# Finer start-up casts with a clamped first ELU, regrouped A products, slower weight-job pacing, and a split final output row block

A Trainium2 kernel in raw Bass for eight cores, reviewed for correctness before it was run.

## The reference

~~~python
import numpy as np
import jax
import jax.numpy as jnp
def _softmax(x, axis=-1):
    return jax.nn.softmax(x, axis=axis)
def _gelu(x):
    return jax.nn.gelu(x, approximate=True)
def _silu(x):
    return jax.nn.silu(x)
def _sigmoid(x):
    return jax.nn.sigmoid(x)
def _layernorm(x, axis=-1, eps=1e-5):
    m = jnp.mean(x, axis=axis, keepdims=True)
    v = jnp.var(x, axis=axis, keepdims=True)
    return (x - m) / jnp.sqrt(v + eps)
def _scatter_add(tgt, idx, src, axis=0):
    return tgt.at[idx].add(src)
def _segment_sum(src, seg, n):
    return jax.ops.segment_sum(src, seg, n)
kernel_name = 'mk_seq_postln_d1_jaxref_1024_2afbf0'
def setup_inputs(seed: int = 0):
    np.random.seed(seed)
    _w = jnp.asarray
    def _L0_attn_setup():
        import jax, jax.numpy as jnp
        import numpy as np
        EPS = 1e-06
        N_HEADS = 16
        def elu_feature_map(x):
            return jax.nn.elu(x) + 1.0
        key = jax.random.key(seed)
        ks = jax.random.split(key, 5)
        B, S, D = (4, 4096, 1024)
        scale = 1.0 / np.sqrt(D)
        x = jax.random.normal(ks[0], (B, S, D), dtype=jnp.float32)
        Wq = jax.random.normal(ks[1], (D, D), dtype=jnp.float32) * scale
        Wk = jax.random.normal(ks[2], (D, D), dtype=jnp.float32) * scale
        Wv = jax.random.normal(ks[3], (D, D), dtype=jnp.float32) * scale
        Wo = jax.random.normal(ks[4], (D, D), dtype=jnp.float32) * scale
        return {'x': x, 'Wq': Wq, 'Wk': Wk, 'Wv': Wv, 'Wo': Wo}
    _L0_attn_in = _L0_attn_setup()
    def _L0_ffn_setup():
        import jax, jax.numpy as jnp
        import numpy as np
        DIM = 1024
        HIDDEN = 3072
        SCALE = 1.0 / 127.0
        def _dequant(w_int, dtype):
            return w_int.astype(dtype) * jnp.asarray(SCALE, dtype)
        key = jax.random.key(seed)
        k_x, k_g, k_u, k_d = jax.random.split(key, 4)
        x = jax.random.normal(k_x, (4, 2048, DIM), dtype=jnp.float32)
        w_gate = jax.random.randint(k_g, (HIDDEN, DIM), -127, 128, dtype=jnp.int32)
        w_up = jax.random.randint(k_u, (HIDDEN, DIM), -127, 128, dtype=jnp.int32)
        w_down = jax.random.randint(k_d, (DIM, HIDDEN), -127, 128, dtype=jnp.int32)
        return {'x': x, 'w_gate': w_gate, 'w_up': w_up, 'w_down': w_down}
    _L0_ffn_in = _L0_ffn_setup()
    _d = {
        "L0_attn_x": _L0_attn_in["x"],
        "L0_attn_Wq": _L0_attn_in["Wq"],
        "L0_attn_Wk": _L0_attn_in["Wk"],
        "L0_attn_Wv": _L0_attn_in["Wv"],
        "L0_attn_Wo": _L0_attn_in["Wo"],
        "L0_ffn_w_gate": _L0_ffn_in["w_gate"],
        "L0_ffn_w_up": _L0_ffn_in["w_up"],
        "L0_ffn_w_down": _L0_ffn_in["w_down"],
    }
    _x0 = _d["L0_attn_x"]
    _d["L0_attn_x"] = jax.random.normal(jax.random.fold_in(jax.random.key(seed), 1), (16, 2048, 1024), dtype=_x0.dtype)
    del _x0
    return _d
def reference(L0_attn_x, L0_attn_Wq, L0_attn_Wk, L0_attn_Wv, L0_attn_Wo, L0_ffn_w_gate, L0_ffn_w_up, L0_ffn_w_down):
    def _L0_attn_ref(x, Wq, Wk, Wv, Wo):
        import jax, jax.numpy as jnp
        import numpy as np
        EPS = 1e-06
        N_HEADS = 16
        def elu_feature_map(x):
            return jax.nn.elu(x) + 1.0
        B, S, D = x.shape
        H = N_HEADS
        hd = D // H
        q = (x @ Wq.T).reshape(B, S, H, hd)
        k = (x @ Wk.T).reshape(B, S, H, hd)
        v = (x @ Wv.T).reshape(B, S, H, hd)
        q = elu_feature_map(q)
        k = elu_feature_map(k)
        KV = jnp.einsum('bshd,bshe->bhde', k, v)
        out = jnp.einsum('bshd,bhde->bshe', q, KV)
        k_sum = k.sum(axis=1)
        z = jnp.einsum('bshd,bhd->bsh', q, k_sum)[..., None]
        out = out / (z + EPS)
        out = out.reshape(B, S, D)
        return out @ Wo.T
    def _L0_ffn_ref(x, w_gate, w_up, w_down):
        import jax, jax.numpy as jnp
        import numpy as np
        DIM = 1024
        HIDDEN = 3072
        SCALE = 1.0 / 127.0
        def _dequant(w_int, dtype):
            return w_int.astype(dtype) * jnp.asarray(SCALE, dtype)
        wg = _dequant(w_gate, x.dtype)
        wu = _dequant(w_up, x.dtype)
        wd = _dequant(w_down, x.dtype)
        gate = jnp.einsum('bsd,hd->bsh', x, wg)
        up = jnp.einsum('bsd,hd->bsh', x, wu)
        h = jax.nn.silu(gate) * up
        return jnp.einsum('bsh,dh->bsd', h, wd)
    x = L0_attn_x
    x = _layernorm(x + _L0_attn_ref(x, L0_attn_Wq, L0_attn_Wk, L0_attn_Wv, L0_attn_Wo), axis=-1)
    x = _layernorm(x + _L0_ffn_ref(x, L0_ffn_w_gate, L0_ffn_w_up, L0_ffn_w_down), axis=-1)
    return x
~~~

## The kernel before

This version passed the check below.

Parts that the change does not touch are left out, as marked.

~~~python
import contextlib
import numpy as np
import concourse.bass as bass
import concourse.mybir as mybir
from concourse.bass_utils import run_bass_kernel_spmd
F32 = mybir.dt.float32
BF16 = mybir.dt.bfloat16
I32 = mybir.dt.int32
AF = mybir.ActivationFunctionType
ALU = mybir.AluOpType
NCORES = 8
SEQ = 2048
NSEQ = 2
D = 1024
NJ = 8
H = 16
HD = 64
FF = 3072
NM = 24
TOKENS = NSEQ * SEQ
TILE = 512
NT = TOKENS // TILE
TPS = SEQ // TILE
CPT = TILE // 128
NCH = SEQ // 128
NP = NJ // 2
INV127 = 1.0 / 127.0
EPS_ATTN = 1e-6
EPS_LN = 1e-5
SB0 = 2176
NLN = 6
NSTG = 3
NORM_STEPS = 4
JOB_GU = NJ
JOB_WD = NJ + 2 * NM
def jobs_in(t):
    return {2: 9, 3: 9, 4: 10, 5: 6, 6: 6, 7: 7}[t]
def tensor_order():
    o = [("H", t, 4 * h + c) for h in range(2) for t in (0, 1) for c in range(CPT)]
    for t in (0, 1):
        o += [("V", t, c) for c in range(CPT)]
    for t in (0, 1):
        o += [("Q", t, c) for c in range(CPT)]
    for t in range(2, NT):
        for c in range(CPT):
            o.append(("K", t, c))
            if t == TPS:
                o.append(("A", 0, c))
        for c in range(CPT):
            o.append(("V", t, c))
        if t <= TPS:
            for c in range(CPT):
                o.append(("Q", t, c))
                if t == TPS - 1 and c == 2:
                    o.append(("S", 0, 0))
                if t == TPS:
                    o.append(("A", 0, 4 + c))
    o += [("O", 0, 0), ("Q", 5, 0), ("Q", 5, 1), ("A", 1, 0), ("O", 0, 1), ("A", 1, 1),
          ("Q", 5, 2), ("A", 1, 2), ("Q", 5, 3), ("A", 1, 3), ("O", 0, 2), ("A", 1, 4),
          ("Q", 6, 0), ("A", 1, 5), ("Q", 6, 1), ("A", 1, 6), ("O", 0, 3), ("A", 1, 7),
          ("Q", 6, 2), ("S", 1, 0), ("Q", 6, 3)]
    o += [("Q", 7, c) for c in range(CPT)]
    for t in range(NT):
        for m in range(NM):
            o.append(("G", t, m))
        if t + 1 < NT:
            o += [("O", t + 1, 0), ("D", t, 0), ("O", t + 1, 1), ("D", t, 1),
                  ("O", t + 1, 2), ("O", t + 1, 3), ("D", t, 2), ("D", t, 3)]
        else:
            o += [("D", t, c) for c in range(CPT)]
    return o
def bank_places():
    place, used, last = {}, [0] * 4, -1
# ... lines 74 to 101 left out
def build_program():
    nc = bass.Bass("TRN2", target_bir_lowering=False,
                   detect_race_conditions=False, dynamic_dma_scratch_size=2048)
    x_hbm = nc.dram_tensor("x", [TOKENS, D], F32, kind="ExternalInput")
    xt_hbm = nc.dram_tensor("xt", [NT, 4, 128, D], F32, kind="ExternalInput")
    w_imgs = {n: nc.dram_tensor(n, [NJ, 128, D], F32, kind="ExternalInput")
              for n in ("wq", "wk", "wv", "wo")}
    wi_imgs = {n: nc.dram_tensor(n, [NM, 128, D], I32, kind="ExternalInput")
               for n in ("wgi", "wui", "wdi")}
    out_hbm = nc.dram_tensor("out", [TOKENS, D], F32, kind="ExternalOutput")
    scr_gu = nc.dram_tensor("scr_gu", [NM, 128, 2 * D], BF16)
    scr_q = nc.dram_tensor("scr_q", [NT * CPT, 128, D], BF16)
# ... lines 114 to 116 left out
    with contextlib.ExitStack() as ctx:
        E = ctx.enter_context
# ... lines 119 to 131 left out
        wq = at("wq_sb", 96, [128, NJ, D], BF16)
        wd = at("wd_sb", 64, [128, NM, D], BF16)
        wo = at("wo_sb", 112, [128, NJ, D], BF16)
        wgu = at("wgu", 112, [128, 4, 2 * D], BF16)
        xT = at("xT", 128, [128, 3, NJ, TILE], BF16)
        h_fm = at("h_fm", 128, [128, NM, TILE], BF16)
        xt_stage = at("xt_stage", 152, [128, 2, D], F32)
        x_f32 = at("x_f32", 152, [128, 2, D], F32)
        v_tm = at("v_tm", 160, [128, 4, D], BF16)
        ln1T = at("ln1T", 160, [128, NJ, TILE], BF16)
        q_stage = at("q_stage", 168, [128, CPT, D], BF16)
        outb = at("outb", 168, [128, 2, D], F32)
        wst = at("wst", 176, [128, NSTG, D], F32)
        wbf = at("wbf", 188, [128, NSTG, D], BF16)
        texp = at("texp", 194, [128, 3, D], BF16)
        z_f32 = at("z_f32", 200, [128, 2, H], F32)
        ksum_all = at("ksum_all", 204, [128, NSEQ, D], BF16)
        kvt_bd = at("kvt_bd", 208, [128, NJ, 128], BF16)
        ksum = at("ksum", 210, [128, D], F32)
        ksum_bf = at("ksum_bf", 214, [128, D], BF16)
        silu_b = at("silu_b", 218, [128, 2, TILE], BF16)
        stats = at("stats", 220, [128, 4, 16], F32)
        consts = at("consts", 220.5, [128, 4], F32)
        ones = at("ones", 220.625, [128, 128], BF16)
        a_mat = (a_mat0, a_mat1)
        wst_i = wst[:].bitcast(I32)
        ps = [E(nc.psum_tensor(f"ps{i}", [128, D], F32)) for i in range(4)]
        def S(name):
            return E(nc.semaphore(name))
        pair_done = [S(f"pair_done{i}") for i in range(4)]
        pair_free = [S(f"pair_free{i}") for i in range(4)]
        pe_kv = S("pe_kv")
        dve_const, dve_xt, dve_w, dve_min = S("dve_const"), S("dve_xt"), S("dve_w"), S("dve_min")
        dve_kvt, dve_norm, dve_qn = S("dve_kvt"), S("dve_norm"), S("dve_qn")
        dve_bn, dve_var, dve_ln = S("dve_bn"), S("dve_var"), S("dve_ln")
        act_xt, act_exp, act_silu = S("act_xt"), S("act_exp"), S("act_silu")
        pool_ks, pool_ksb, pool_w = S("pool_ks"), S("pool_ksb"), S("pool_w")
        pool_rstd = S("pool_rstd")
        pool_xt, pool_w3 = S("pool_xt"), S("pool_w3")
        d_xe = [S(f"d_xe{i}") for i in range(4)]
        d_xt = [S(f"d_xt{i}") for i in range(2)]
        d_w = [S(f"d_w{i}") for i in range(8)]
        d_wst = [S(f"d_wst{i}") for i in range(NSTG)]
        d_wbf = [S(f"d_wbf{i}") for i in range(NSTG)]
# ... lines 176 to 179 left out
        d_lt = [S(f"d_lt{i}") for i in range(2)]
        d_out = [S(f"d_out{i}") for i in range(2)]
        d_gu = [S(f"d_gu{i}") for i in range(4)]
        def done(kind, t, i):
            p, n = place[kind, t, i]
            return pair_done[p], n + 1
        def freed(kind, t, i):
            p, n = place[kind, t, i]
            return pair_free[p], n + 1
        def bank_pair(kind, t, i):
            return ps[place[kind, t, i][0]]
        kv_ps = ps[3]
        def xt_place(t, s):
            if t in (0, 2, 3):
                return xt_early[:, s, :], d_xe[s], 16 * (1, 0, 2, 3)[t]
            if t == 1 and s >= 2:
                return wst[:, s - 2, :], d_wst[s - 2], 16
            return xt_stage[:, s % 2, :], d_xt[s % 2], 16 * (1 if t == 1 else 2 * (t - TPS) + s // 2 + 2)
        def wst_loads(n):
            return n // NSTG + 1 + (1 if n % NSTG < 2 else 0)
        def w_cast(n):
            if n < 4:
                return dve_w, n + 1
            return (pool_w3, n - 3) if n < 16 else (dve_w, 4 + n - 15)
        def w_slab(n):
            h, jj = divmod(n % 8, 4)
            return (wk, wv, wq)[n // 8][:, 2 * jj:2 * jj + 2, h * 512:(h + 1) * 512]
        def w_staged(n):
            return w_stage[:, n % 8, :].rearrange("p (a b) -> p a b", a=2)
        def xt_cast(t, s):
            if t == 0:
                return act_xt, s + 1
            return (pool_xt, s + 1) if t == 1 else (dve_xt, 4 * (t - 2) + s + 1)
        def sync_program(e):
            def load_xt(t, s):
                buf, sem, value = xt_place(t, s)
                if t in (2, 3):
                    e.wait_ge(*xt_cast(2 * (t - 2), s))
                elif t == TPS and s < 2:
                    e.wait_ge(*xt_cast(1, s))
                elif t >= TPS:
                    e.wait_ge(*(xt_cast(t, s - 2) if s >= 2 else xt_cast(t - 1, s + 2)))
                e.dma_start(buf, xt_hbm[t, s]).then_inc(sem, 16)
            def load_w(n):
                if n >= 8:
                    e.wait_ge(*w_cast(n - 8))
                img = w_imgs[("wk", "wv", "wq")[n // 8]]
                e.dma_start(w_stage[:, n % 8, :], img[n % 8]).then_inc(d_w[n % 8], 16)
            def job(n):
                r = n % NSTG
                if n < JOB_WD + NM:
                    if n >= NSTG:
                        e.wait_ge(pool_w, n - NSTG + 1)
                    elif n < 2:
                        e.wait_ge(*xt_cast(1, 2 + n))
                    if n < JOB_GU:
                        e.dma_start(wst[:, r, :], w_imgs["wo"][n]).then_inc(d_wst[r], 16)
# ... lines 237 to 249 left out
            def load_q(t, c):
                if t:
                    e.wait_ge(d_qt[c], 16 * t)
                else:
                    e.wait_ge(*w_cast(23))
                e.wait_ge(d_qst[c], 16 * (t + 1))
                e.dma_start(q_ld[:, c, :], scr_q[CPT * t + c]).then_inc(d_ql[c], 16)
# ... lines 257 to 262 left out
            def load_x(t, c):
                n = 2 * t + c // 2
                if n:
                    pt, pc = (t, c - 2) if c >= 2 else (t - 1, c + 2)
                    e.wait_ge(dve_ln, ln_no["O", pt, pc] + 1)
                else:
                    e.wait_ge(*xt_cast(NT - 1, 3))
                tok0 = t * TILE + c * 128
                e.dma_start(x_f32[:, c % 2, :], x_hbm[tok0:tok0 + 128, :]).then_inc(d_x[c % 2], 16)
            def transpose_ln1(t, c):
                n = 2 * t + c // 2
                e.wait_ge(dve_ln, ln_no["O", t, c] + 1)
                if t:
                    e.wait_ge(*done("G", t - 1, NM - 1))
                else:
                    e.wait_ge(pe_kv, NSEQ * NCH)
                if n:
                    e.wait_ge(d_lt[c % 2], 16 * n)
                e.dma_start(ln1T[:, :, c * 128:(c + 1) * 128], ln1_bf[:, ln_slot[t, c], :],
                            transpose=True).then_inc(d_lt[c % 2], 16)
            def load_slab(t, m):
# ... lines 284 to 286 left out
                if t or m >= 4:
                    e.wait_ge(*(done("G", t, m - 4) if m >= 4 else done("G", t - 1, NM - 4 + m)))
                else:
                    e.wait_ge(*done("A", 1, NJ - 1))
                e.dma_start(wgu[:, m % 4, :], scr_gu[m]).then_inc(d_gu[m % 4], 16)
            def store_out(t, c):
                e.wait_ge(dve_ln, ln_no["D", t, c] + 1)
                tok0 = t * TILE + c * 128
                e.dma_start(out_hbm[tok0:tok0 + 128, :], outb[:, c % 2, :]).then_inc(d_out[c % 2], 16)
            for s in range(4):
                load_xt(0, s)
                load_w(s)
            for s in range(4):
                load_xt(1, s)
            for n in range(4, 24):
                load_w(n)
# ... lines 303 to 346 left out
                job(n + k)
            n += 3
            for t in range(NT):
                for m in range(NM):
                    if m + 4 < NM:
                        load_slab(t, m + 4)
                    if t == 0 and n < JOB_WD + NM:
                        job(n)
                        n += 1
                    if t and m == 0:
                        store_out(t - 1, 2)
                    if t and m == 2:
                        store_out(t - 1, 3)
                    if t + 1 < NT and m in (3, 4):
                        load_x(t + 1, m - 3)
                    if t + 1 < NT and m % 5 == 0 and m:
                        transpose_q(t + 1, m // 5 - 1)
                    if t + 2 < NT and m % 5 == 2 and m > 5:
                        load_q(t + 2, m // 5 - 1)
                if t + 1 < NT:
# ... lines 367 to 371 left out
                    transpose_ln1(t + 1, 1)
                    load_x(t + 1, 3)
                    store_out(t, 1)
                    transpose_ln1(t + 1, 2)
                    transpose_ln1(t + 1, 3)
                else:
                    for c in range(CPT):
                        store_out(t, c)
            e.wait_ge(d_out[0], 16 * 2 * NT)
            e.wait_ge(d_out[1], 16 * 2 * NT)
        def tensor_program(e):
            def claim(kind, t, i):
                p, n = place[kind, t, i]
                if n:
                    e.wait_ge(pair_free[p], n)
                if p == 3 and (kind, t) != ("V", 0):
                    e.wait_ge(dve_kvt, 4)
                return ps[p], pair_done[p]
            def project(kind, t, c, w):
                out, sem = claim(kind, t, c)
                for j in range(NJ):
                    if kind == "K" and c == 0 and j % 2 == 0:
                        e.wait_ge(*xt_cast(t, j // 2))
                    for hl in range(2):
                        mm = e.matmul(out[:, hl * 512:(hl + 1) * 512],
                                      xT[:, t % 3, j, c * 128:(c + 1) * 128],
                                      w[:, j, hl * 512:(hl + 1) * 512],
                                      start=(j == 0), stop=(j == NJ - 1))
                mm.then_inc(sem, 1)
            def k_group(t, c):
                project("K", t, c, wk)
            def v_group(t, c):
                project("V", t, c, wv)
            def q_group(t, c):
                if (t, c) == (0, 0):
                    e.wait_ge(*w_cast(23))
                project("Q", t, c, wq)
            def kv(t, c):
                n = CPT * t + c
                e.wait_ge(*freed("K", t, c))
                e.wait_ge(*freed("V", t, c))
                if n == 0:
                    e.wait_ge(*freed("V", 0, 3))
                elif n == NCH:
                    e.wait_ge(dve_kvt, 2)
                for i in range(NJ):
                    mm = e.matmul(kv_ps[:, i * 128:(i + 1) * 128],
                                  v_tm[:, n % 4, i * 128:(i + 1) * 128],
                                  k_tm[:, n % 8, i * 128:(i + 1) * 128],
                                  start=(n % NCH == 0 and i % 4 == 0), stop=(n % NCH == NCH - 1),
                                  skip_group_check=True)
                mm.then_inc(pe_kv, 1)
            def s_group(s):
                out, sem = claim("S", s, 0)
                e.wait_ge(pool_ksb, s + 1)
                e.wait_ge(dve_const, 1)
                for hl in range(2):
                    hs = slice(hl * 512, (hl + 1) * 512)
                    mm = e.matmul(out[:, hs], ones[:], ksum_bf[:, hs], start=True, stop=True)
                mm.then_inc(sem, 1)
            def a_group(s, i):
                out, sem = claim("A", s, i)
                e.wait_ge(dve_kvt, 2 * (s + 1))
                e.wait_ge(pool_w, NJ)
                for hl in range(2):
                    mm = e.matmul(out[:, hl * 512:(hl + 1) * 512], kvt_bd[:, i, :],
                                  wo[:, i, hl * 512:(hl + 1) * 512], start=True, stop=True)
                mm.then_inc(sem, 1)
            def o_group(t, c):
                s = t // TPS
                out, sem = claim("O", t, c)
                e.wait_ge(d_qt[c], 16 * (t + 1))
                e.wait_ge(*freed("A", s, NJ - 1))
                e.wait_ge(*freed("A", s, NJ - 2))
                for i in range(NJ):
                    for hl in range(2):
                        mm = e.matmul(out[:, hl * 512:(hl + 1) * 512],
                                      q_fm[:, i, c * 128:(c + 1) * 128],
                                      a_mat[s][:, i, hl * 512:(hl + 1) * 512],
                                      start=(i == 0), stop=(i == NJ - 1))
                mm.then_inc(sem, 1)
            def gu_group(t, m):
                out, sem = claim("G", t, m)
                if m == 0:
                    for r in range(2):
                        e.wait_ge(d_lt[r], 16 * 2 * (t + 1))
                e.wait_ge(d_gu[m % 4], 16 * (6 * t + m // 4 + 1))
                for gi in range(2):
                    for j in range(NJ):
                        mm = e.matmul(out[:, gi * 512:(gi + 1) * 512],
                                      wgu[:, m % 4, gi * D + j * 128:gi * D + (j + 1) * 128],
                                      ln1T[:, j, :], start=(j == 0), stop=(j == NJ - 1))
                mm.then_inc(sem, 1)
            def d_group(t, c):
                out, sem = claim("D", t, c)
                if t == 0 and c == 0:
                    e.wait_ge(pool_w, JOB_WD + NM)
                for m in range(NM):
                    if c == 0 and m >= NM - 4:
                        e.wait_ge(*freed("G", t, m))
                    for hl in range(2):
                        mm = e.matmul(out[:, hl * 512:(hl + 1) * 512],
                                      h_fm[:, m, c * 128:(c + 1) * 128],
                                      wd[:, m, hl * 512:(hl + 1) * 512],
                                      start=(m == 0), stop=(m == NM - 1))
                mm.then_inc(sem, 1)
            def head_mm(t, h, c, j):
                return e.matmul(ps[c][:, t * 512:(t + 1) * 512],
                                xT[:, t, j, c * 128:(c + 1) * 128],
                                wk[:, j, h * 512:(h + 1) * 512],
                                start=(j == 0), stop=(j == NJ - 1))
            for t, h in ((0, 0), (1, 0), (0, 1)):
                for j in range(NJ):
                    if j % 2 == 0:
                        if h == 0:
                            e.wait_ge(*xt_cast(t, j // 2))
                        if t == 0:
                            e.wait_ge(*w_cast(4 * h + j // 2))
                    for c in range(CPT):
                        if h and j == 0:
                            e.wait_ge(*freed("H", t, c))
                        mm = head_mm(t, h, c, j)
                        if j == NJ - 1:
                            mm.then_inc(pair_done[c], 1)
            for c in range(CPT):
                e.wait_ge(*freed("H", 1, c))
                for j in range(NJ):
                    mm = head_mm(1, 1, c, j)
                mm.then_inc(pair_done[c], 1)
            for hl in range(2):
                for c in range(CPT):
                    if hl == 0:
                        out, sem = claim("V", 0, c)
                    else:
                        out, sem = ps[c], pair_done[c]
                    for j in range(NJ):
                        if c == 0 and j % 2 == 0:
                            e.wait_ge(*w_cast(8 + 4 * hl + j // 2))
                        mm = e.matmul(out[:, hl * 512:(hl + 1) * 512],
                                      xT[:, 0, j, c * 128:(c + 1) * 128],
                                      wv[:, j, hl * 512:(hl + 1) * 512],
                                      start=(j == 0), stop=(j == NJ - 1))
                    if hl:
                        mm.then_inc(sem, 1)
            for c in range(CPT):
                v_group(1, c)
# ... lines 518 to 520 left out
                elif c == 2:
                    kv(1, 0)
                    kv(1, 1)
                else:
                    kv(1, 2)
            for c in range(CPT):
# ... lines 527 to 530 left out
                q_group(1, c)
            for t in range(2, NT):
                for c in range(CPT):
                    k_group(t, c)
                    if t > TPS + 1 and c == 0:
                        kv(t - 1, 3)
                    if t == TPS:
                        a_group(0, c)
                for c in range(CPT):
                    v_group(t, c)
                    if c:
                        kv(t, c - 1)
                if t <= TPS:
                    for c in range(CPT):
                        q_group(t, c)
                        if c == 0:
                            kv(t, 3)
                        if t == TPS - 1 and c == 2:
                            s_group(0)
                        if t == TPS:
                            a_group(0, 4 + c)
            o_group(0, 0)
            kv(7, 3)
            q_group(5, 0)
            q_group(5, 1)
            a_group(1, 0)
            o_group(0, 1)
            a_group(1, 1)
            q_group(5, 2)
            a_group(1, 2)
            q_group(5, 3)
            a_group(1, 3)
            o_group(0, 2)
            a_group(1, 4)
            q_group(6, 0)
            a_group(1, 5)
# ... lines 567 to 575 left out
            for t in range(NT):
                for m in range(NM):
                    gu_group(t, m)
                if t + 1 < NT:
# ... lines 580 to 582 left out
                    d_group(t, 1)
                    o_group(t + 1, 2)
                    o_group(t + 1, 3)
                    d_group(t, 2)
                    d_group(t, 3)
                else:
                    for c in range(CPT):
                        d_group(t, c)
        def vector_program(e):
            def cast_xt(t, s):
                buf, sem, value = xt_place(t, s)
                e.wait_ge(sem, value)
                if t >= 3:
                    e.wait_ge(*done("Q", t - 3, 3))
                e.tensor_copy(xT[:, t % 3, 2 * s:2 * s + 2, :].rearrange("p a b -> p (a b)"),
                              buf).then_inc(dve_xt, 1)
            def cast_w(n):
                e.wait_ge(d_w[n % 8], 16 * (n // 8 + 1))
                e.tensor_copy(w_slab(n), w_staged(n)).then_inc(dve_w, 1)
            def elu_fin(kind, t, i, out, cols=slice(0, D)):
                n = kq_no[kind, t, i]
                p, u = place[kind, t, i]
                te = texp[:, n % 3, 0:cols.stop - cols.start]
                e.wait_ge(act_exp, n + 1)
                e.tensor_scalar_min(te, te, 1.0).then_inc(dve_min, 1)
                e.wait_ge(dve_min, n + 1)
                e.scalar_tensor_tensor(out, ps[p][:, cols], 0.0, te,
                                       ALU.max, ALU.add).then_inc(pair_free[p], 1)
            def k_half_fin(t, h, c):
                elu_fin("H", t, 4 * h + c, k_tm[:, CPT * t + c, h * 512:(h + 1) * 512],
                        slice(t * 512, (t + 1) * 512))
            def k_fin(t, c):
                n = CPT * t + c
# ... lines 616 to 632 left out
            def normalise(t, c, step):
# ... lines 634 to 636 left out
                if step == 0:
                    e.wait_ge(d_ql[c], 16 * (t + 1))
                    e.wait_ge(*freed("S", t // TPS, 0))
                    e.tensor_tensor(prod[:], q, ksum_all[:, t // TPS, :], ALU.mult
                                    ).then_inc(dve_norm, 1)
                elif step == 1:
                    e.wait_ge(dve_norm, n + 1)
                    e.tensor_reduce(z, prod[:].rearrange("p (h d) -> p h d", h=H),
                                    mybir.AxisListType.X, ALU.add).then_inc(dve_norm, 1)
                elif step == 2:
                    e.wait_ge(dve_norm, n + 2)
# ... lines 648 to 655 left out
            def layer_norm(n, src, out):
                st = stats[:, n % 4, :]
                e.bn_stats(st[:, 0:6], src[:, 0:512]).then_inc(dve_bn, 1)
                e.bn_stats(st[:, 6:12], src[:, 512:1024]).then_inc(dve_bn, 1)
                e.wait_ge(dve_bn, 3 * n + 2)
                e.bn_aggr(st[:, 12:14], st[:, 0:12]).then_inc(dve_bn, 1)
                e.wait_ge(dve_bn, 3 * n + 3)
                e.tensor_scalar_add(st[:, 14:15], st[:, 13:14], EPS_LN).then_inc(dve_var, 1)
                e.wait_ge(pool_rstd, n + 1)
                e.tensor_scalar(out, src, st[:, 12:13], st[:, 15:16],
                                ALU.subtract, ALU.mult).then_inc(dve_ln, 1)
            def out_fin(t, c):
                p, u = place["O", t, c]
                x = x_f32[:, c % 2, :]
                e.wait_ge(d_x[c % 2], 16 * (2 * t + c // 2 + 1))
                e.wait_ge(pair_done[p], u + 1)
                e.scalar_tensor_tensor(x, ps[p][:], 1.0, x, ALU.mult, ALU.add
                                       ).then_inc(pair_free[p], 1)
                e.wait_ge(pair_free[p], u + 1)
                layer_norm(ln_no["O", t, c], x, ln1_bf[:, ln_slot[t, c], :])
            def down_fin(t, c):
                p, u = place["D", t, c]
                y = outb[:, c % 2, :]
                k = 2 * t + c // 2
                if k:
                    e.wait_ge(d_out[c % 2], 16 * k)
                else:
                    for r in range(CPT):
                        e.wait_ge(d_qst[r], 16 * NT)
                e.wait_ge(pair_done[p], u + 1)
                e.scalar_tensor_tensor(y, ps[p][:], INV127, ln1_bf[:, ln_slot[t, c], :],
                                       ALU.mult, ALU.add).then_inc(pair_free[p], 1)
                e.wait_ge(pair_free[p], u + 1)
                layer_norm(ln_no["D", t, c], y, y)
            def h_fin(t, m):
                p, u = place["G", t, m]
                e.wait_ge(act_silu, NM * t + m + 1)
                e.scalar_tensor_tensor(h_fm[:, m, :], ps[p][:, 512:1024], INV127,
                                       silu_b[:, m % 2, :], ALU.mult, ALU.mult
                                       ).then_inc(pair_free[p], 1)
            for n in range(4):
                cast_w(n)
            e.memset(consts[:, 1:2], -0.5)
            e.memset(consts[:, 2:3], INV127)
            e.memset(kvt_bd[:], 0.0)
            e.memset(ones[:], 1.0).then_inc(dve_const, 1)
            for h in range(2):
                for t in (0, 1):
                    for c in range(CPT):
                        k_half_fin(t, h, c)
            for n in range(16, 24):
                cast_w(n)
            for s in range(4):
                cast_xt(2, s)
# ... lines 710 to 749 left out
            for t in range(NT):
                for m in range(NM):
                    h_fin(t, m)
                    if t + 1 < NT and m < 5 * CPT and m % 5:
                        normalise(t + 1, m // 5, m % 5 - 1)
                if t + 1 < NT:
# ... lines 756 to 758 left out
                    down_fin(t, 1)
                    out_fin(t + 1, 2)
                    out_fin(t + 1, 3)
                    down_fin(t, 2)
                    down_fin(t, 3)
                else:
                    for c in range(CPT):
                        down_fin(t, c)
        def scalar_program(e):
            def cast_xt0(s):
                buf, sem, value = xt_place(0, s)
                e.wait_ge(sem, value)
                e.activation(xT[:, 0, 2 * s:2 * s + 2, :].rearrange("p a b -> p (a b)"),
                             buf, AF.Copy).then_inc(act_xt, 1)
            def expo(kind, t, i):
                n = kq_no[kind, t, i]
                p, u = place[kind, t, i]
                e.wait_ge(pair_done[p], u + 1)
                if n >= 3:
                    before = [g for g, k in kq_no.items() if k == n - 3][0]
                    e.wait_ge(*freed(*before))
                if kind == "H":
                    e.activation(texp[:, n % 3, 0:512], ps[p][:, t * 512:(t + 1) * 512],
                                 AF.Exp).then_inc(act_exp, 1)
                else:
                    e.activation(texp[:, n % 3, :], ps[p][:], AF.Exp).then_inc(act_exp, 1)
            def v_fin(t, c):
                n = CPT * t + c
                p, u = place["V", t, c]
                e.wait_ge(pair_done[p], u + 1)
                if n >= 4:
                    e.wait_ge(pe_kv, n - 3)
                e.activation(v_tm[:, n % 4, :], ps[p][:], AF.Copy).then_inc(pair_free[p], 1)
            def a_fin(s, i):
                p, u = place["A", s, i]
                e.wait_ge(pair_done[p], u + 1)
                if s:
                    e.wait_ge(pe_kv, 2 * NCH)
                    e.wait_ge(pool_ks, 2 * NCH)
                elif i == 0:
                    e.wait_ge(*xt_cast(TPS - 1, 3))
                e.activation(a_mat[s][:, i, :], ps[p][:], AF.Copy).then_inc(pair_free[p], 1)
            def s_fin(s):
                p, u = place["S", s, 0]
                e.wait_ge(pair_done[p], u + 1)
                e.activation(ksum_all[:, s, :], ps[p][:], AF.Copy).then_inc(pair_free[p], 1)
            def store_q(t, c):
                e.wait_ge(*freed("Q", t, c))
                e.dma_start(scr_q[CPT * t + c], q_stage[:, c, :]).then_inc(d_qst[c], 16)
            def q_exp(t, c):
# ... lines 809 to 811 left out
            def silu(t, m):
                n = NM * t + m
                p, u = place["G", t, m]
                e.wait_ge(pair_done[p], u + 1)
                if n >= 2:
                    e.wait_ge(*(freed("G", t, m - 2) if m >= 2 else freed("G", t - 1, NM - 2 + m)))
                e.activation(silu_b[:, m % 2, :], ps[p][:, 0:512], AF.Silu,
                             scale=consts[:, 2:3]).then_inc(act_silu, 1)
            for s in range(4):
                cast_xt0(s)
            for h in range(2):
                for t in (0, 1):
                    for c in range(CPT):
                        expo("H", t, 4 * h + c)
            for t in (0, 1):
                for c in range(CPT):
# ... lines 828 to 830 left out
            for c in range(CPT):
                q_exp(1, c)
                if c == 0:
                    store_q(0, 3)
            for t in range(2, NT):
                if t == TPS:
                    e.wait_ge(dve_const, 1)
                for c in range(CPT):
                    expo("K", t, c)
                    if c == 0 and t <= TPS + 1:
                        store_q(t - 1, 3)
                    if t == TPS:
                        a_fin(0, c)
                for c in range(CPT):
                    v_fin(t, c)
                if t <= TPS:
                    for c in range(CPT):
                        q_exp(t, c)
                        if t == TPS - 1 and c == 2:
                            s_fin(0)
                        if t == TPS:
                            a_fin(0, 4 + c)
            q_exp(5, 0)
            q_exp(5, 1)
            a_fin(1, 0)
            a_fin(1, 1)
            q_exp(5, 2)
            a_fin(1, 2)
            q_exp(5, 3)
            a_fin(1, 3)
            a_fin(1, 4)
            q_exp(6, 0)
            store_q(5, 3)
            a_fin(1, 5)
            q_exp(6, 1)
            a_fin(1, 6)
            a_fin(1, 7)
            q_exp(6, 2)
# ... lines 869 to 878 left out
        def gpsimd_program(e):
            def add_k(t, c):
                n = CPT * t + c
                e.wait_ge(*freed("K", t, c))
                if n % NCH == 0:
                    if n:
# ... lines 885 to 895 left out
            def cast_job(n):
# ... lines 897 to 905 left out
                else:
                    m = n - JOB_WD
                    if m == 0:
                        e.wait_ge(*done("K", NT - 1, 3))
                    elif m == 8:
                        e.wait_ge(*done("V", NT - 1, 3))
                    elif m == 16:
                        e.wait_ge(*done("Q", NT - 1, 3))
                    e.tensor_copy(wd[:, m, :], wst_i[:, r, :]).then_inc(pool_w, 1)
            def rstd(kind, t, c):
                n = ln_no[kind, t, c]
                st = stats[:, n % 4, :]
                e.wait_ge(dve_var, n + 1)
                e.tensor_tensor(st[:, 15:16], st[:, 14:15], consts[:, 1:2], ALU.pow
                                ).then_inc(pool_rstd, 1)
            for s in range(4):
                buf, sem, value = xt_place(1, s)
                e.wait_ge(sem, value)
                e.tensor_copy(xT[:, 1, 2 * s:2 * s + 2, :].rearrange("p a b -> p (a b)"),
                              buf).then_inc(pool_xt, 1)
            for n in range(4, 16):
                e.wait_ge(d_w[n % 8], 16 * (n // 8 + 1))
                e.tensor_copy(w_slab(n), w_staged(n)).then_inc(pool_w3, 1)
            for t in (0, 1):
                for c in range(CPT):
                    add_k(t, c)
# ... lines 932 to 934 left out
            for t in range(2, NT):
                for c in range(CPT):
                    add_k(t, c)
                    if c == CPT - 1 and t % TPS == TPS - 1:
                        ksum_fin(t // TPS)
                    if c < 3:
# ... lines 941 to 977 left out
def kernel(L0_attn_x, L0_attn_Wq, L0_attn_Wk, L0_attn_Wv, L0_attn_Wo,
           L0_ffn_w_gate, L0_ffn_w_up, L0_ffn_w_down):
    X = np.ascontiguousarray(np.asarray(L0_attn_x))
# ... lines 981 to 1015 left out
~~~

## The change

The revision shortens the ramp and the tail of the fused linear-attention and FFN kernel. At the start, x and wk are cast in single-j pieces so the first matmuls begin sooner, the exp table is loaded early, and the first sixteen K halves compute exp(min(x,0)) on the scalar engine so the vector engine skips its min. The A products of sequence 0 move between the V groups of tiles 4 and 5, and the remaining weight jobs go out at every other FFN step. The last D group is computed, normalised and stored in two column halves so the output DMA overlaps the end of the work.

~~~diff
--- before.py
+++ after.py
@@ -43,19 +43,17 @@
         o += [("Q", t, c) for c in range(CPT)]
     for t in range(2, NT):
         for c in range(CPT):
             o.append(("K", t, c))
-            if t == TPS:
-                o.append(("A", 0, c))
         for c in range(CPT):
             o.append(("V", t, c))
+            if t in (TPS, TPS + 1):
+                o.append(("A", 0, CPT * (t - TPS) + c))
         if t <= TPS:
             for c in range(CPT):
                 o.append(("Q", t, c))
                 if t == TPS - 1 and c == 2:
                     o.append(("S", 0, 0))
-                if t == TPS:
-                    o.append(("A", 0, 4 + c))
     o += [("O", 0, 0), ("Q", 5, 0), ("Q", 5, 1), ("A", 1, 0), ("O", 0, 1), ("A", 1, 1),
           ("Q", 5, 2), ("A", 1, 2), ("Q", 5, 3), ("A", 1, 3), ("O", 0, 2), ("A", 1, 4),
           ("Q", 6, 0), ("A", 1, 5), ("Q", 6, 1), ("A", 1, 6), ("O", 0, 3), ("A", 1, 7),
           ("Q", 6, 2), ("S", 1, 0), ("Q", 6, 3)]
@@ -143,29 +141,32 @@
         outb = at("outb", 168, [128, 2, D], F32)
         wst = at("wst", 176, [128, NSTG, D], F32)
         wbf = at("wbf", 188, [128, NSTG, D], BF16)
         texp = at("texp", 194, [128, 3, D], BF16)
-        z_f32 = at("z_f32", 200, [128, 2, H], F32)
+        relu_b = at("relu_b", 200, [128, 2, 512], F32)
         ksum_all = at("ksum_all", 204, [128, NSEQ, D], BF16)
         kvt_bd = at("kvt_bd", 208, [128, NJ, 128], BF16)
         ksum = at("ksum", 210, [128, D], F32)
         ksum_bf = at("ksum_bf", 214, [128, D], BF16)
         silu_b = at("silu_b", 218, [128, 2, TILE], BF16)
         stats = at("stats", 220, [128, 4, 16], F32)
         consts = at("consts", 220.5, [128, 4], F32)
         ones = at("ones", 220.625, [128, 128], BF16)
+        z_f32 = at("z_f32", 220.875, [128, 2, H], F32)
         a_mat = (a_mat0, a_mat1)
         wst_i = wst[:].bitcast(I32)
         ps = [E(nc.psum_tensor(f"ps{i}", [128, D], F32)) for i in range(4)]
         def S(name):
             return E(nc.semaphore(name))
         pair_done = [S(f"pair_done{i}") for i in range(4)]
         pair_free = [S(f"pair_free{i}") for i in range(4)]
         pe_kv = S("pe_kv")
+        pe_half, dve_sum, dve_half = S("pe_half"), S("dve_sum"), S("dve_half")
         dve_const, dve_xt, dve_w, dve_min = S("dve_const"), S("dve_xt"), S("dve_w"), S("dve_min")
         dve_kvt, dve_norm, dve_qn = S("dve_kvt"), S("dve_norm"), S("dve_qn")
         dve_bn, dve_var, dve_ln = S("dve_bn"), S("dve_var"), S("dve_ln")
         act_xt, act_exp, act_silu = S("act_xt"), S("act_exp"), S("act_silu")
+        act_relu = S("act_relu")
         pool_ks, pool_ksb, pool_w = S("pool_ks"), S("pool_ksb"), S("pool_w")
         pool_rstd = S("pool_rstd")
         pool_xt, pool_w3 = S("pool_xt"), S("pool_w3")
         d_xe = [S(f"d_xe{i}") for i in range(4)]
@@ -198,19 +199,23 @@
         def wst_loads(n):
             return n // NSTG + 1 + (1 if n % NSTG < 2 else 0)
         def w_cast(n):
             if n < 4:
-                return dve_w, n + 1
-            return (pool_w3, n - 3) if n < 16 else (dve_w, 4 + n - 15)
+                return dve_w, 2 * n + 2
+            return (pool_w3, n - 3) if n < 16 else (dve_w, 8 + n - 15)
+        def wk_cast_j(j):
+            return dve_w, j + 1
+        def xt_cast_j(t, j):
+            return (act_xt, pool_xt)[t], j + 1
         def w_slab(n):
             h, jj = divmod(n % 8, 4)
             return (wk, wv, wq)[n // 8][:, 2 * jj:2 * jj + 2, h * 512:(h + 1) * 512]
         def w_staged(n):
             return w_stage[:, n % 8, :].rearrange("p (a b) -> p a b", a=2)
         def xt_cast(t, s):
-            if t == 0:
-                return act_xt, s + 1
-            return (pool_xt, s + 1) if t == 1 else (dve_xt, 4 * (t - 2) + s + 1)
+            if t < 2:
+                return xt_cast_j(t, 2 * s + 1)
+            return dve_xt, 4 * (t - 2) + s + 1
         def sync_program(e):
             def load_xt(t, s):
                 buf, sem, value = xt_place(t, s)
                 if t in (2, 3):
@@ -292,8 +297,16 @@
             def store_out(t, c):
                 e.wait_ge(dve_ln, ln_no["D", t, c] + 1)
                 tok0 = t * TILE + c * 128
                 e.dma_start(out_hbm[tok0:tok0 + 128, :], outb[:, c % 2, :]).then_inc(d_out[c % 2], 16)
+            def store_last():
+                tok0 = TOKENS - 128
+                for hl, (sem, value) in enumerate(((dve_half, 1),
+                                                   (dve_ln, ln_no["D", NT - 1, CPT - 1] + 1))):
+                    hs = slice(hl * 512, (hl + 1) * 512)
+                    e.wait_ge(sem, value)
+                    e.dma_start(out_hbm[tok0:tok0 + 128, hs], outb[:, (CPT - 1) % 2, hs]
+                                ).then_inc(d_out[(CPT - 1) % 2], 16)
             for s in range(4):
                 load_xt(0, s)
                 load_w(s)
             for s in range(4):
@@ -349,9 +362,9 @@
             for t in range(NT):
                 for m in range(NM):
                     if m + 4 < NM:
                         load_slab(t, m + 4)
-                    if t == 0 and n < JOB_WD + NM:
+                    if t == 0 and m % 2 and n < JOB_WD + NM:
                         job(n)
                         n += 1
                     if t and m == 0:
                         store_out(t - 1, 2)
@@ -374,12 +387,13 @@
                     store_out(t, 1)
                     transpose_ln1(t + 1, 2)
                     transpose_ln1(t + 1, 3)
                 else:
-                    for c in range(CPT):
+                    for c in range(CPT - 1):
                         store_out(t, c)
+                    store_last()
             e.wait_ge(d_out[0], 16 * 2 * NT)
-            e.wait_ge(d_out[1], 16 * 2 * NT)
+            e.wait_ge(d_out[1], 16 * (2 * NT + 1))
         def tensor_program(e):
             def claim(kind, t, i):
                 p, n = place[kind, t, i]
                 if n:
@@ -423,9 +437,9 @@
                 mm.then_inc(pe_kv, 1)
             def s_group(s):
                 out, sem = claim("S", s, 0)
                 e.wait_ge(pool_ksb, s + 1)
-                e.wait_ge(dve_const, 1)
+                e.wait_ge(dve_const, 2)
                 for hl in range(2):
                     hs = slice(hl * 512, (hl + 1) * 512)
                     mm = e.matmul(out[:, hs], ones[:], ksum_bf[:, hs], start=True, stop=True)
                 mm.then_inc(sem, 1)
@@ -440,10 +454,11 @@
             def o_group(t, c):
                 s = t // TPS
                 out, sem = claim("O", t, c)
                 e.wait_ge(d_qt[c], 16 * (t + 1))
-                e.wait_ge(*freed("A", s, NJ - 1))
-                e.wait_ge(*freed("A", s, NJ - 2))
+                if t % TPS == 0 and c == 0:
+                    e.wait_ge(*freed("A", s, NJ - 1))
+                    e.wait_ge(*freed("A", s, NJ - 2))
                 for i in range(NJ):
                     for hl in range(2):
                         mm = e.matmul(out[:, hl * 512:(hl + 1) * 512],
                                       q_fm[:, i, c * 128:(c + 1) * 128],
@@ -474,20 +489,30 @@
                                       h_fm[:, m, c * 128:(c + 1) * 128],
                                       wd[:, m, hl * 512:(hl + 1) * 512],
                                       start=(m == 0), stop=(m == NM - 1))
                 mm.then_inc(sem, 1)
+            def d_last():
+                out, sem = claim("D", NT - 1, CPT - 1)
+                for hl in range(2):
+                    for m in range(NM):
+                        mm = e.matmul(out[:, hl * 512:(hl + 1) * 512],
+                                      h_fm[:, m, (CPT - 1) * 128:CPT * 128],
+                                      wd[:, m, hl * 512:(hl + 1) * 512],
+                                      start=(m == 0), stop=(m == NM - 1))
+                    mm.then_inc((pe_half, sem)[hl], 1)
             def head_mm(t, h, c, j):
                 return e.matmul(ps[c][:, t * 512:(t + 1) * 512],
                                 xT[:, t, j, c * 128:(c + 1) * 128],
                                 wk[:, j, h * 512:(h + 1) * 512],
                                 start=(j == 0), stop=(j == NJ - 1))
             for t, h in ((0, 0), (1, 0), (0, 1)):
                 for j in range(NJ):
-                    if j % 2 == 0:
-                        if h == 0:
-                            e.wait_ge(*xt_cast(t, j // 2))
+                    if h == 0:
+                        e.wait_ge(*xt_cast_j(t, j))
                         if t == 0:
-                            e.wait_ge(*w_cast(4 * h + j // 2))
+                            e.wait_ge(*wk_cast_j(j))
+                    elif j % 2 == 0:
+                        e.wait_ge(*w_cast(4 + j // 2))
                     for c in range(CPT):
                         if h and j == 0:
                             e.wait_ge(*freed("H", t, c))
                         mm = head_mm(t, h, c, j)
@@ -533,23 +558,21 @@
                 for c in range(CPT):
                     k_group(t, c)
                     if t > TPS + 1 and c == 0:
                         kv(t - 1, 3)
-                    if t == TPS:
-                        a_group(0, c)
                 for c in range(CPT):
                     v_group(t, c)
                     if c:
                         kv(t, c - 1)
+                    if t in (TPS, TPS + 1):
+                        a_group(0, CPT * (t - TPS) + c)
                 if t <= TPS:
                     for c in range(CPT):
                         q_group(t, c)
                         if c == 0:
                             kv(t, 3)
                         if t == TPS - 1 and c == 2:
                             s_group(0)
-                        if t == TPS:
-                            a_group(0, 4 + c)
             o_group(0, 0)
             kv(7, 3)
             q_group(5, 0)
             q_group(5, 1)
@@ -585,10 +608,11 @@
                     o_group(t + 1, 3)
                     d_group(t, 2)
                     d_group(t, 3)
                 else:
-                    for c in range(CPT):
+                    for c in range(CPT - 1):
                         d_group(t, c)
+                    d_last()
         def vector_program(e):
             def cast_xt(t, s):
                 buf, sem, value = xt_place(t, s)
                 e.wait_ge(sem, value)
@@ -598,15 +622,20 @@
                               buf).then_inc(dve_xt, 1)
             def cast_w(n):
                 e.wait_ge(d_w[n % 8], 16 * (n // 8 + 1))
                 e.tensor_copy(w_slab(n), w_staged(n)).then_inc(dve_w, 1)
+            def cast_wk_j(j):
+                if j % 2 == 0:
+                    e.wait_ge(d_w[j // 2], 16)
+                e.tensor_copy(wk[:, j, 0:512], w_staged(j // 2)[:, j % 2, :]).then_inc(dve_w, 1)
             def elu_fin(kind, t, i, out, cols=slice(0, D)):
                 n = kq_no[kind, t, i]
                 p, u = place[kind, t, i]
                 te = texp[:, n % 3, 0:cols.stop - cols.start]
                 e.wait_ge(act_exp, n + 1)
-                e.tensor_scalar_min(te, te, 1.0).then_inc(dve_min, 1)
-                e.wait_ge(dve_min, n + 1)
+                if kind != "H":
+                    e.tensor_scalar_min(te, te, 1.0).then_inc(dve_min, 1)
+                    e.wait_ge(dve_min, n + 1 - 4 * CPT)
                 e.scalar_tensor_tensor(out, ps[p][:, cols], 0.0, te,
                                        ALU.max, ALU.add).then_inc(pair_free[p], 1)
             def k_half_fin(t, h, c):
                 elu_fin("H", t, 4 * h + c, k_tm[:, CPT * t + c, h * 512:(h + 1) * 512],
@@ -686,18 +715,45 @@
                 e.scalar_tensor_tensor(y, ps[p][:], INV127, ln1_bf[:, ln_slot[t, c], :],
                                        ALU.mult, ALU.add).then_inc(pair_free[p], 1)
                 e.wait_ge(pair_free[p], u + 1)
                 layer_norm(ln_no["D", t, c], y, y)
+            def down_fin_last():
+                t, c = NT - 1, CPT - 1
+                n = ln_no["D", t, c]
+                p, u = place["D", t, c]
+                y = outb[:, c % 2, :]
+                st = stats[:, n % 4, :]
+                e.wait_ge(d_out[c % 2], 16 * (2 * t + c // 2))
+                for hl in range(2):
+                    hs = slice(hl * 512, (hl + 1) * 512)
+                    if hl == 0:
+                        e.wait_ge(pe_half, 1)
+                    else:
+                        e.wait_ge(pair_done[p], u + 1)
+                    e.scalar_tensor_tensor(y[:, hs], ps[p][:, hs], INV127,
+                                           ln1_bf[:, ln_slot[t, c], hs], ALU.mult, ALU.add
+                                           ).then_inc(dve_sum, 1)
+                    e.wait_ge(dve_sum, hl + 1)
+                    e.bn_stats(st[:, 6 * hl:6 * hl + 6], y[:, hs]).then_inc(dve_bn, 1)
+                e.wait_ge(dve_bn, 3 * n + 2)
+                e.bn_aggr(st[:, 12:14], st[:, 0:12]).then_inc(dve_bn, 1)
+                e.wait_ge(dve_bn, 3 * n + 3)
+                e.tensor_scalar_add(st[:, 14:15], st[:, 13:14], EPS_LN).then_inc(dve_var, 1)
+                e.wait_ge(pool_rstd, n + 1)
+                e.tensor_scalar(y[:, 0:512], y[:, 0:512], st[:, 12:13], st[:, 15:16],
+                                ALU.subtract, ALU.mult).then_inc(dve_half, 1)
+                e.tensor_scalar(y[:, 512:1024], y[:, 512:1024], st[:, 12:13], st[:, 15:16],
+                                ALU.subtract, ALU.mult).then_inc(dve_ln, 1)
             def h_fin(t, m):
                 p, u = place["G", t, m]
                 e.wait_ge(act_silu, NM * t + m + 1)
                 e.scalar_tensor_tensor(h_fm[:, m, :], ps[p][:, 512:1024], INV127,
                                        silu_b[:, m % 2, :], ALU.mult, ALU.mult
                                        ).then_inc(pair_free[p], 1)
-            for n in range(4):
-                cast_w(n)
             e.memset(consts[:, 1:2], -0.5)
-            e.memset(consts[:, 2:3], INV127)
+            e.memset(consts[:, 2:3], INV127).then_inc(dve_const, 1)
+            for j in range(NJ):
+                cast_wk_j(j)
             e.memset(kvt_bd[:], 0.0)
             e.memset(ones[:], 1.0).then_inc(dve_const, 1)
             for h in range(2):
                 for t in (0, 1):
@@ -761,26 +817,31 @@
                     out_fin(t + 1, 3)
                     down_fin(t, 2)
                     down_fin(t, 3)
                 else:
-                    for c in range(CPT):
+                    for c in range(CPT - 1):
                         down_fin(t, c)
+                    down_fin_last()
         def scalar_program(e):
-            def cast_xt0(s):
-                buf, sem, value = xt_place(0, s)
-                e.wait_ge(sem, value)
-                e.activation(xT[:, 0, 2 * s:2 * s + 2, :].rearrange("p a b -> p (a b)"),
-                             buf, AF.Copy).then_inc(act_xt, 1)
+            def cast_xt0(j):
+                buf, sem, value = xt_place(0, j // 2)
+                if j % 2 == 0:
+                    e.wait_ge(sem, value)
+                js = slice(j % 2 * TILE, (j % 2 + 1) * TILE)
+                e.activation(xT[:, 0, j, :], buf[:, js], AF.Copy).then_inc(act_xt, 1)
             def expo(kind, t, i):
                 n = kq_no[kind, t, i]
                 p, u = place[kind, t, i]
                 e.wait_ge(pair_done[p], u + 1)
                 if n >= 3:
                     before = [g for g, k in kq_no.items() if k == n - 3][0]
                     e.wait_ge(*freed(*before))
                 if kind == "H":
-                    e.activation(texp[:, n % 3, 0:512], ps[p][:, t * 512:(t + 1) * 512],
-                                 AF.Exp).then_inc(act_exp, 1)
+                    e.activation(relu_b[:, n % 2, :], ps[p][:, t * 512:(t + 1) * 512],
+                                 AF.Relu, scale=-1.0).then_inc(act_relu, 1)
+                    e.wait_ge(act_relu, n + 1)
+                    e.activation(texp[:, n % 3, 0:512], relu_b[:, n % 2, :],
+                                 AF.Exp, scale=-1.0).then_inc(act_exp, 1)
                 else:
                     e.activation(texp[:, n % 3, :], ps[p][:], AF.Exp).then_inc(act_exp, 1)
             def v_fin(t, c):
                 n = CPT * t + c
@@ -816,10 +877,12 @@
                 if n >= 2:
                     e.wait_ge(*(freed("G", t, m - 2) if m >= 2 else freed("G", t - 1, NM - 2 + m)))
                 e.activation(silu_b[:, m % 2, :], ps[p][:, 0:512], AF.Silu,
                              scale=consts[:, 2:3]).then_inc(act_silu, 1)
-            for s in range(4):
-                cast_xt0(s)
+            e.wait_ge(dve_const, 1)
+            e.activation(texp[:, 0, 0:1], consts[:, 2:3], AF.Exp)
+            for j in range(NJ):
+                cast_xt0(j)
             for h in range(2):
                 for t in (0, 1):
                     for c in range(CPT):
                         expo("H", t, 4 * h + c)
@@ -833,24 +896,22 @@
                 if c == 0:
                     store_q(0, 3)
             for t in range(2, NT):
                 if t == TPS:
-                    e.wait_ge(dve_const, 1)
+                    e.wait_ge(dve_const, 2)
                 for c in range(CPT):
                     expo("K", t, c)
                     if c == 0 and t <= TPS + 1:
                         store_q(t - 1, 3)
-                    if t == TPS:
-                        a_fin(0, c)
                 for c in range(CPT):
                     v_fin(t, c)
+                    if t in (TPS, TPS + 1):
+                        a_fin(0, CPT * (t - TPS) + c)
                 if t <= TPS:
                     for c in range(CPT):
                         q_exp(t, c)
                         if t == TPS - 1 and c == 2:
                             s_fin(0)
-                        if t == TPS:
-                            a_fin(0, 4 + c)
             q_exp(5, 0)
             q_exp(5, 1)
             a_fin(1, 0)
             a_fin(1, 1)
@@ -917,13 +978,14 @@
                 st = stats[:, n % 4, :]
                 e.wait_ge(dve_var, n + 1)
                 e.tensor_tensor(st[:, 15:16], st[:, 14:15], consts[:, 1:2], ALU.pow
                                 ).then_inc(pool_rstd, 1)
-            for s in range(4):
-                buf, sem, value = xt_place(1, s)
-                e.wait_ge(sem, value)
-                e.tensor_copy(xT[:, 1, 2 * s:2 * s + 2, :].rearrange("p a b -> p (a b)"),
-                              buf).then_inc(pool_xt, 1)
+            for j in range(NJ):
+                buf, sem, value = xt_place(1, j // 2)
+                if j % 2 == 0:
+                    e.wait_ge(sem, value)
+                js = slice(j % 2 * TILE, (j % 2 + 1) * TILE)
+                e.tensor_copy(xT[:, 1, j, :], buf[:, js]).then_inc(pool_xt, 1)
             for n in range(4, 16):
                 e.wait_ge(d_w[n % 8], 16 * (n // 8 + 1))
                 e.tensor_copy(w_slab(n), w_staged(n)).then_inc(pool_w3, 1)
             for t in (0, 1):
~~~

## The check

The check is the build for the chip, then a run in the instruction-level simulator with its race detector on. The run must end, and the outputs must be finite and agree with the reference within bounds. The ways it can end:

A. it passes
B. a data race: two accesses to the same memory (SBUF, PSUM or DRAM) that nothing orders, a PSUM bank conflict among them
C. a semaphore race: a wait that different increments can meet, or an increment or clear that is not ordered with a wait and can change what the wait sees
D. deadlock or hang: instructions wait on each other for ever, whether the build finds the cycle, the simulator stops, or the run times out
E. NaN or inf turns up in an output or on the way
F. wrong values: finite, but they differ from the reference by more than the check allows
G. a read of memory that was never written or still holds another tile's data, or an access out of bounds
H. the build refuses the kernel: no space, an operand or instruction that the hardware rules do not allow, or a check of the builder such as low-precision accumulation
I. the chip stops the program with an error

## The review, before the run

**Weight-job pacing (least trust).** `if t == 0 and m % 2 and n < JOB_WD + NM` halves the slots in tile 0 from 24 to 12. `d_group(0, 0)` waits `pool_w` for JOB_WD + NM = 80. Sync must therefore reach the FFN loop with n at least 68, where the old code needed only 56. The starting n is set in omitted lines. `jobs_in` sums to 47, the visible tail adds 3, and the rest is in omitted lines. A cast with n ≥ 72 waits for `done("Q", NT - 1, 3)`, so a natural stop is pool 72 and sync 75, leaving 5 jobs. If more than 12 remained, the PE would hang.
- Order inside the loop is safe. `load_slab(0, 4)` already waits for G(0,0), which needs all four ln1 transposes. No rstd of O(0,·) can therefore depend on a later job.

**Final half stores.** Both DMAs in `store_last` increment `d_out[1]` and may be in flight together. Elsewhere the code serialises DMAs that share a semaphore, as `transpose_ln1` does. The only later wait is `16 * (2 * NT + 1)` = 272. There are 8 stores for c=1, 7 for c=3 and 2 halves, 17 in all, so only the full sum meets it. `down_fin_last` waits 16·15 = 240 before either half is issued.

**Split D group.** `pe_half` covers columns 0–511 and `pair_done` the rest. Each half is its own 2 KiB bank, so the DVE reads one while the PE writes the other. `dve_sum` orders each sum before its `bn_stats`. `dve_bn` still gains 3, and `dve_var` and `dve_ln` gain 1 each. `pair_free` is not raised, but nobody claims after D(7,3).

**Start-up counts.**
- `dve_w`: eight `cast_wk_j` give 1..8, so `w_cast(n<4)` = 2n+2 is right. n=16..23 give 9..16, matching `8 + n - 15`.
- `act_xt` and `pool_xt` reach 8. `xt_cast(t, s)` = 2s+2 covers both j of a staging slot before reload.
- PE pass (0,1) waits `w_cast(4 + j // 2)` on even j, which covers j and j+1.
- `dve_const` is 1 after the consts and 2 after `ones`. `s_group` and the scalar program at t == TPS were both raised to 2.

**H-phase ELU.**
- exp(-relu(-x)) equals exp(min(x,0)), so dropping the min for H is exact.
- `act_relu` n+1 orders the relu write before the exp read.
- `relu_b` has two slots. Before slot n is reused, the ACT has waited for relu n+1, which follows exp n.
- The sixteen H groups come first in `kq_no`, so `n + 1 - 4 * CPT` starts `dve_min` at 1.
- The unsignalled table-warming write to `texp[:, 0, 0:1]` precedes the casts whose `act_xt` the PE awaits before `pair_done`, so H(0)'s overwrite follows it.

**A groups.** `tensor_order`, the PE and the ACT all place A(0, 4(t−4)+c) directly after V(t,c) for t=4,5, so recomputed bank places agree. Tiles 4 and 5 still hold 28 groups, so the later rotation is unchanged. `v_fin(5,c)` waits `pe_kv` 17+c, met by kv(4,c), all issued by Q(4,0). No cycle appears. A(0,7) still precedes the end of the second KV. `a_fin(0,0)` keeps its wait on `xt_cast(TPS - 1, 3)`.

**O groups.** The freed-A waits remain on O(0,0) and O(4,0), the first readers of each `a_mat`. Later O groups follow on the same engine.

**Space.** `relu_b` fills 200–204 KiB between `texp` and `ksum_all`. `z_f32` takes 220.875–221 KiB after `ones`. With SB0 = 2176 the end is 228480 bytes, under 229376.

**Numerics.** Layer norm arithmetic is the same, only split by columns.

A 73%, B 5%, C 8%, D 9%, E 1%, F 1%, G 1%, H 1%, I 1%
Forecast: A

## The result

The version passed the check. It also gave the right result on a Trainium2 chip.

## Which parts matter

Each of these was run through the same check:

- the change without its part at lines 607 to 782 (from `e.tensor_scalar_min(te, te, 1.0).then_inc(dve_min, 1)`) of the kernel before: was refused by the build ("IndexError: index 4 for dimension 1 is out of range [0, 4) for [128, 4, 1024]. Note bass does not support negative indexing. /   line 1001, in build_program: blk.scalar(scalar_program) /   line 851, in scalar_program: cast_xt0(j)")
- the change without its part at lines 820 to 925 (from `for s in range(4):`) of the kernel before: deadlocked ("DeadlockException: Deadlock detected! / simulate(): machine quiescent with 5 timeline(s) still parked — deadlock: /   core 0 I-11103: parked on SemWait { wait: SyncWait { sync_type: semaphore, id: 100, ant_name: Some("pair_done0"), wait_mode: sem_ge_imm, wait_value: Some(1), wait_reg: None }, receive_overhead_ns: 4 }")

## Why

The version passed the check and gave the right result on the chip. The two left-out runs bear only on the start-up casts. The other places rest on the code and on the whole version's pass.

**Start-up counts.** The definition and the caller of `cast_xt0` changed together, and both left-out runs split them.
- Without lines 607 to 782, the old body met the new `for j in range(NJ)`. The build refused `cast_xt0(j)` with index 4 on a [128, 4, 1024] tensor, which fits `xt_early[:, s, :]` in `xt_place`. That variant never ran, so it does not test the relu clamp or the split tail.
- Without lines 820 to 925, the old `for s in range(4)` met the new body, which casts one j per call. `act_xt` then stops at 4. In ScalarE order, the four casts come first, then the first `expo`, which waits for `pair_done0` at 1. In TensorE order, pass (0, 0) waits `xt_cast_j(0, 4)`, that is `act_xt` 5, before the j = 7 matmuls that carry `mm.then_inc(pair_done[c], 1)`. TensorE waits for an increment that nobody issues, and ScalarE waits for TensorE. The parked wait on `pair_done0`, value 1, fits this; the message does not name the engine.

In the full version eight casts meet eight waits. For tiles 0 and 1 `xt_cast` becomes 2s + 2, so a staging slot is reloaded only after both of its j pieces are read. A value of 2s + 1 would let the reload overtake the second piece (not run). `w_cast` uses 2n + 2 for the same reason.

**First ELU.** exp(-relu(-x)) is exp(min(x, 0)), so skipping the min for H keeps the value. `e.wait_ge(dve_min, n + 1 - 4 * CPT)` subtracts the sixteen H groups that no longer raise `dve_min`. Keeping `n + 1` would make VectorE wait for 17 after its first increment and stop there (not run).

**Constants.** `dve_const` now reaches 1 after `consts` and 2 after `ones`. `s_group` waits for 2. At 1, that wait would no longer cover the `ones` memset, and the order would rest on other waits, such as the one on `pool_ksb`, which Pool raises after waits on later VectorE work (not run).

**Split tail.** `pe_half` rises after all 24 matmuls of columns 0–511, and `pair_done` after the rest. Each half is one 2 KiB bank, and the Trainium skill (PSUM — Partial Sum Buffer) says engines on different banks do not collide. `dve_sum` orders each sum before its `bn_stats`. `dve_half` releases the first store while VectorE writes only the other columns.

On `d_out[1]` there are 8 + 7 ordinary stores and 2 halves, 17 in all, which matches `16 * (2 * NT + 1)` = 272. The earlier wait for 240 needs the first 15, and neither half is issued before it. The old 256 could have been met before the last half landed (not run).

**O and A groups.** The freed-A waits stay on O(0,0) and O(4,0), the first TensorE readers of each `a_mat`. Later O groups follow in program order. `tensor_order`, TensorE and ScalarE all place A(0, 4(t − 4) + c) after V(t, c) for t = 4 and 5.

**Job pacing.** The loop now offers 12 slots in tile 0, and `d_group(0, 0)` waits for `pool_w` 80. If all later jobs come from those slots, n must be at least 68 on entry. The starting n is in left-out lines. The pass shows that 80 was reached, but not by what margin.

**Not settled.** No run isolates the pacing, the clamp, the moved A products or the split tail. `bank_places` and `kq_no` are not printed in full. No timing is shown.

## On a chip

A chip run still has to show what the simulator only models, such as the activation tables behind the new Relu and Exp pair; the Trainium skill (ScalarE: Activation LUTs) says a function missing from the active set gives wrong values with no fault. The stated result on a Trainium2 chip was right, which answers this for the run made. Nothing shown says whether the shorter ramp and tail save time there.

## The review in hindsight

The forecast was right. What decided it was recounting each altered semaphore against its waits: `dve_w`, `act_xt`, `pool_xt`, `dve_const`, the offset on `dve_min`, and the 17 stores on `d_out[1]`. The left-out run that deadlocked shows that one of these counts, `act_xt` at 8, is needed.

Two steps claimed more than the lines support. "so a natural stop is pool 72 and sync 75, leaving 5 jobs" estimates n from Pool's runtime waits, but n on entry to the FFN loop is fixed at build time by the calls to `job`. The review's other statement, that n must be at least 68, is the one that holds if no left-out line issues further jobs, and it rightly left that open.

"Tiles 4 and 5 still hold 28 groups, so the later rotation is unchanged" has the right count, but the equal count does not by itself fix the banks, because most of `bank_places` is not printed. The safer ground was also given: the waits are recomputed from the same order that TensorE and ScalarE follow.

## What to carry to other kernels

When a producer is cut into finer pieces, change the loop that calls it, the number of increments and every wait value together; here a new body under the old loop stopped at four increments and deadlocked. Where a semaphore also guards buffer reuse, the wait must count the last piece read from the buffer, not the first. When two DMAs in flight share a semaphore, a wait for less than the full sum can pass before a given one has landed, as the Trainium skill (DMA: Bandwidth & Descriptors) warns, so recount the final value after splitting a store.
